# A change to a kernel

A Trainium2 kernel in raw Bass. Each change is traced through the code before it is run; then its result is given, and at the end why.

## The inputs

The reference program's inputs, by name, type and shape:

~~~text
x: float32 [2, 512, 128]
ctx_1024: float32 [2, 77, 128]
fside_BxSxS2_0: float32 [2, 512, 77]
mask_BxSxS2_ik1: int32 [2, 512, 77]
g_xattn: float32 [1]
g_ffn: float32 [1]
L0_xattn_wq_k: float32 [128, 128]
L0_xattn_wq_b: float32 [128]
L0_xattn_wk_k: float32 [128, 128]
L0_xattn_wk_b: float32 [128]
L0_xattn_wv_k: float32 [128, 128]
L0_xattn_wv_b: float32 [128]
L0_xattn_wo_k: float32 [128, 128]
L0_xattn_wo_b: float32 [128]
L0_ffn_ln_gamma: float32 [128]
L0_ffn_ln_beta: float32 [128]
L0_ffn_router_w: float32 [128, 8]
L0_ffn_gate_up_w: float32 [8, 128, 1024]
L0_ffn_down_w: float32 [8, 512, 128]
L0_ffn_shared_gate_up_w: float32 [128, 256]
L0_ffn_shared_down_w: float32 [128, 128]
~~~

## The kernel

This version passes the check below. Parts that the changes do not touch are left out, as marked.

~~~python
from contextlib import ExitStack
import concourse.bass as bass
from concourse import mybir
ALU = mybir.AluOpType
ACT = mybir.ActivationFunctionType
F32 = mybir.dt.float32
F32R = mybir.dt.float32r
BF16 = mybir.dt.bfloat16
I32 = mybir.dt.int32
U32 = mybir.dt.uint32
AX_X = mybir.AxisListType.X
def gated_block(nc, x, ctx_in, group_prob, mask, g_xattn, g_ffn, wq, bq, wk, bk, wv, bv, wo, bo,
                ln_gamma, ln_beta, router_w, gate_up_w, down_w, sh_gate_up_w, sh_down_w, out):
    P = 128
    B, S, D = x.shape
    S2 = ctx_in.shape[1]
    KP = S2 + S2 % 2
    H, DH = 16, D // 16
    G = 4
    HG = H // G
    TPB = S // P
    NT = B * TPB
    TOK = B * S
    E, F = down_w.shape[0], down_w.shape[1]
    FS = sh_down_w.shape[0]
    FC = F // P
    TOPK = 2
    PAIRS = TOPK * NT
    SLOT_TILES = TOK * TOPK // P + E - 1
    JC = SLOT_TILES + SLOT_TILES % 2
    EPS = 1e-5
    SP = 3 * P // G
    QU = 2 * P
    QSCALE = float(DH) ** -0.5
    assert D == P and FS == P and H == G * HG and HG * KP <= 512
# ... lines 36 to 39 left out
    normed_dram = nc.dram_tensor("normed_rows", (TOK, D), F32, kind="Internal").ap()
    chosen_dram = nc.dram_tensor("chosen_rows", (TOPK * TOK + SLOT_TILES * P, D), F32, kind="Internal").ap()
    with ExitStack() as ctx:
        def sb(name, shape, dt=F32):
            return ctx.enter_context(nc.sbuf_tensor(name, shape, dt))
        attention = ExitStack()
        def at(name, shape, dt=F32):
            return attention.enter_context(nc.sbuf_tensor(name, shape, dt))
        def sem(name):
            return ctx.enter_context(nc.semaphore(name))
        quad = ctx.enter_context(nc.psum_tensor("banks0to3", [P, 4, 512], F32))
        bank = [quad[:, i, :] for i in range(4)] + \
            [ctx.enter_context(nc.psum_tensor(f"bank{i}", [P, 512], F32))[:] for i in range(4, 8)]
# ... lines 53 to 56 left out
        router_sb = sb("router_sb", [P, E])
# ... lines 58 to 64 left out
        ones = sb("ones", [P, P], BF16)
        upto = sb("upto", [P, E, E])
        iota_i = sb("iota_i", [P, P], I32)
        iota_f = sb("iota_f", [P, P])
        row_i = sb("row_i", [P, PAIRS], I32)
        row_f = sb("row_f", [P, PAIRS])
        dump_i = sb("dump_i", [P, JC], I32)
        dump_f = sb("dump_f", [P, JC])
        neghalf = sb("neghalf", [P, NT])
        z_sb = sb("z_sb", [P, NT, D])
        zT = sb("zT", [P, TOK])
        tanh_g = sb("tanh_g", [P, 2])
        xb = sb("xb", [P, NT, D])
        x1 = sb("x1", [P, NT, D])
# ... lines 79 to 117 left out
        stats2 = sb("stats2", [P, NT, 6])
        meanvar2 = sb("meanvar2", [P, NT, 2])
        veps2 = sb("veps2", [P, NT])
        rstd2 = sb("rstd2", [P, NT])
        veps3 = sb("veps3", [P, NT])
        rstd3 = sb("rstd3", [P, NT])
        rr = sb("rr", [P, NT])
        z2 = z_sb
        x2T = zT
# ... lines 127 to 131 left out
        member = sb("member", [P, NT, E], BF16)
        gap = sb("gap", [P, NT])
        egap = sb("egap", [P, NT])
        egap1 = sb("egap1", [P, NT])
        wgt = sb("wgt", [P, TOPK, NT])
        wgt_g = sb("wgt_g", [P, TOPK, NT])
# ... lines 138 to 147 left out
        slot_i = sb("slot_i", [P, PAIRS], I32)
        sj_i = sb("sj_i", [P, PAIRS], I32)
        sr_i = sb("sr_i", [P, PAIRS], I32)
        sj_f = sb("sj_f", [P, PAIRS])
        sr_f = sb("sr_f", [P, PAIRS])
        hot_rt = sb("hot_r", [P, PAIRS, P], F32R)
        hot_r = hot_rt[:]
        hot_j = sb("hot_j", [P, PAIRS, JC])
        w_hi = sb("w_hi", [P, PAIRS], F32R)
        vals = sb("vals", [P, PAIRS, 4])
        hot_v = sb("hot_v", [P, PAIRS, 4, JC], F32R)
        row_l = sb("row_l", [P, JC])
        row_li = sb("row_li", [P, JC], I32)
        used = sb("used", [P, JC])
        gidx = sb("gidx", [P, JC], I32)
        sidx = sb("sidx", [P, JC], I32)
        wslot = sb("wslot", [P, JC])
# ... lines 165 to 170 left out
        sh_hT = sb("sh_hT", [P, TOK])
        base = sb("base", [P, NT, D])
# ... lines 173 to 195 left out
        def _(sp):
# ... lines 197 to 219 left out
            sp.dma_start(shgu_sb[:], sh_gate_up_w).then_inc(s["sh_in"], 16)
            sp.dma_start(shdown_sb[:], sh_down_w).then_inc(s["sh_in"], 16)
            for e in range(E):
                sp.dma_start(gu_sb[:, e * 2 * F:(e + 1) * 2 * F], gate_up_w[e]).then_inc(s["w_in"], 16)
                sp.dma_start(down_sb[:, e * FC * D:(e + 1) * FC * D].rearrange("p (c d) -> p c d", c=FC),
                             down_w[e].rearrange("(c p) d -> p c d", p=P)).then_inc(s["w_in"], 16)
            sp.wait_ge(s["z2_s"], NT)
            sp.dma_start(normed_dram.rearrange("(t p) d -> p t d", p=P), z2[:]).then_inc(s["z2_out"], 16)
            sp.wait_ge(s["scat_s"], 16 * SLOT_TILES)
            sp.dma_start(chosen[:], chosen_dram[0:TOPK * TOK, :].rearrange("(k t p) d -> p k t d", k=TOPK, p=P))\
                .then_inc(s["chosen_s"], 16)
            sp.wait_ge(s["result_s"], 1)
            sp.dma_start(out_tiles, result[:]).then_inc(s["out_s"], 16)
            sp.wait_ge(s["out_s"], 16)
        @block.gpsimd
        def _(pool):
# ... lines 236 to 242 left out
            for b in range(B):
                half = slice(b * TPB, (b + 1) * TPB)
                pool.wait_ge(s["veps_s"], b + 1)
                pool.tensor_tensor(rstd[:, half], veps[:, half], neghalf[:, half], ALU.pow).then_inc(s["rstd_s"], 1)
            pool.wait_ge(s["ident_s"], 1)
            pool.tensor_copy(ident_r[:], ident[:]).then_inc(s["identr_s"], 1)
            pool.memset(k_stack[:, :, :, :, S2:KP].bitcast(F32), 0.0).then_inc(s["kz_s"], 1)
            pool.memset(v_pad[:], 0.0).then_inc(s["vz_s"], 1)
            pool.iota(row_i[:], [[TOK, TOPK], [P, NT]], base=0, channel_multiplier=1).then_inc(s["iota_s"], 1)
            pool.iota(dump_i[:], [[P, JC]], base=TOPK * TOK, channel_multiplier=1).then_inc(s["iota_s"], 1)
            pool.memset(ones[:], 1.0).then_inc(s["const"], 1)
            pool.memset(earlier[:], 1.0).then_inc(s["const"], 1)
            pool.memset(upto[:], 1.0).then_inc(s["const"], 1)
# ... lines 256 to 276 left out
            for t in range(NT):
# ... lines 278 to 283 left out
                if t == 1:
                    pool.wait_ge(s["bog_s"], 1)
                    pool.wait_ge(s["x_in0"], 16)
                    pool.wait_ge(s["x_in1"], 16)
                    pool.tensor_tensor(xb[:], x_sb[:], bo_g[:].rearrange("p (a d) -> p a d", a=1).to_broadcast([P, NT, D]),
                                       ALU.add).then_inc(s["xb_s"], 1)
            pool.wait_ge(s["ve2_s"], 1)
            pool.tensor_tensor(rstd2[:], veps2[:], neghalf[:], ALU.pow).then_inc(s["rs2_s"], 1)
            pool.wait_ge(s["ve3_s"], 1)
            pool.tensor_tensor(rstd3[:], veps3[:], neghalf[:], ALU.pow).then_inc(s["rs3_s"], 1)
            pool.wait_ge(s["z2_out"], 16)
            pool.wait_ge(s["list_s"], 3)
            def gather(j):
                if j >= 2:
                    pool.wait_ge(s["xgT_ps"], j - 1)
                pool.indirect_dma_start(xg[:, j % 2, :], None, normed_dram,
                                        bass.IndirectOffsetOnAxis(ap=gidx[:, j:j + 1], axis=0))\
                    .then_inc(s[f"xg_s{j % 2}"], 16)
            def scatter(j):
                pool.wait_ge(s["yy_s"], j + 1)
                pool.indirect_dma_start(chosen_dram, bass.IndirectOffsetOnAxis(ap=sidx[:, j:j + 1], axis=0),
                                        y_all[:, j, :], None).then_inc(s["scat_s"], 16)
            for j in range(SLOT_TILES):
                gather(j)
# ... lines 308 to 315 left out
            def evac(dst, src):
                return act.activation(dst, src, ACT.Copy)
            def thrice(dst, src):
                return act.activation(dst[:], src[:].rearrange("p (g a r) -> p g a r", g=G, a=1)
                                      .to_broadcast([P, G, 3, P // G]), ACT.Copy)
# ... lines 321 to 336 left out
            def q_round(n):
                for g in range(G):
                    act.wait_ge(s["q_ps"], n * G + g + 1)
                    act.activation(q_stack[:, g, n * QU:(n + 1) * QU], bank[4 + g][0:SP, 0:QU],
                                   ACT.Identity, bias=bq_sb[:, g:g + 1]).then_inc(s["qhi_s"], 1)
# ... lines 342 to 345 left out
            def exp_tile(t):
                u = t % 2
                act.wait_ge(s["shift_s"], t + 1)
                if t >= 2:
                    act.wait_ge(s["prob_s"], t - 1)
                    act.wait_ge(s["sum_s"], t - 1)
                act.activation(expd[:, u], shifted[:, u], ACT.Exp).then_inc(s["exp_s"], 1)
# ... lines 353 to 384 left out
            def silu_tile(j, u):
                act.wait_ge(s["clip_s"], j + 1)
                act.activation(silu[:, u], gate[:, u], ACT.Silu).then_inc(s["silu_s"], 1)
            def hidT_tile(j, u):
                act.wait_ge(s["hT_ps"], j + 1)
                evac(hidT[:, u], bank[6]).then_inc(s["hT_s"], 1)
            def y_tile(j, u):
                act.wait_ge(s["yy_ps"], j + 1)
                act.activation(y_all[:, bass.ds(j, 1), :].rearrange("p a d -> p (a d)"), bank[7][:, 0:D],
                               ACT.Copy, scale=wslot[:, bass.ds(j, 1)]).then_inc(s["yy_s"], 1)
# ... lines 395 to 411 left out
        def _(pe):
# ... lines 413 to 417 left out
            def rows_transposed(b):
                pe.wait_ge(s["z_s"], TPB * (b + 1))
                for t in range(TPB):
                    m = pe.transpose(bank[b][:, t * P:(t + 1) * P], z_sb[:, b * TPB + t, :], ident[:])
                m.then_inc(s["zT_ps"], 1)
# ... lines 423 to 445 left out
            def values():
                pe.wait_ge(s["v_in"], 32)
                pe.wait_ge(s["qlo_s"], G + 1)
                pe.wait_ge(s["qhi_s"], G + 1)
                for b in range(B):
                    m = pe.matmul(bank[4][0:S2, b * D:(b + 1) * D], ctxT[:, b, :], wv_sb[:], start=True, stop=True)
                m.then_inc(s["v_ps"], 1)
# ... lines 453 to 477 left out
            def attend(t):
                b, u = t // TPB, t % 2
                pe.wait_ge(s["prob_s"], t + 1)
                if t == 0:
                    pe.wait_ge(s["v_s"], B * HG)
                    pe.wait_ge(s["qlo_s"], TOK // QU * G)
                    pe.wait_ge(s["qhi_s"], TOK // QU * G)
                def turn(i):
                    k = HG * t + i
                    if k >= 2:
                        pe.wait_ge(s["pt_sb"], k - 1)
                    for g in range(G):
                        m = pe.transpose(bank[4 + i % 2][0:S2, g * P:(g + 1) * P], prob[:, u, G * g + i, :], ident[:])
                    m.then_inc(s["pt_ps"], 1)
                def weigh(i):
                    pe.wait_ge(s["pt_sb"], HG * t + i + 1)
                    if i == 0 and t >= 2:
                        pe.wait_ge(s["x1_s"], t - 1)
                    for g in range(G):
                        m = pe.matmul(bank[6 + u][32 * g:32 * g + 32, 0:P],
                                      v_pad[:, b, g, i].rearrange("p a d -> p (a d)"), probT[0:S2, u, i, g, :],
                                      start=(i == 0), stop=(i == HG - 1))
                    return m
                turn(0)
                turn(1)
                for i in range(HG):
                    m = weigh(i)
                    if i + 2 < HG:
                        turn(i + 2)
                    elif i + 2 == HG and t + 3 < NT:
                        scores(t + 3)
                m.then_inc(s["o_ps"], 1)
                pe.wait_ge(s["rwide_s"], t + 1)
                pe.transpose(bank[6 + u][:, P:2 * P], rsum_wide[:, u].rearrange("p h d -> p (h d)"), ident[:])\
                    .then_inc(s["r_ps"], 1)
            def project(t):
                pe.wait_ge(s["att_s"], t + 1)
                if t == 0:
                    pe.wait_ge(s["small_in"], 32)
                pe.matmul(bank[6 + t % 2][:, 2 * P:2 * P + D], attT[:, t % 2], wo_sb[:], start=True, stop=True).then_inc(s["y_ps"], 1)
# ... lines 518 to 524 left out
                    attend(t - 2)
                if t >= 3:
                    project(t - 3)
            for b in range(B):
                pe.wait_ge(s["z2_s"], TPB * (b + 1))
                for t in range(TPB):
                    m = pe.transpose(bank[b][:, t * P:(t + 1) * P], z2[:, b * TPB + t, :], ident[:])
                m.then_inc(s["x2_ps"], 1)
            for t in range(NT):
                if t % TPB == 0:
                    pe.wait_ge(s["x2_s"], t // TPB + 1)
                m = pe.matmul(bank[2][:, t * E:(t + 1) * E], x2T[:, t * P:(t + 1) * P], router_sb[:],
                              start=True, stop=True)
            m.then_inc(s["log_ps"], 1)
            pe.wait_ge(s["sh_in"], 32)
            pe.wait_ge(s["x2_s"], B)
            for b in range(B):
                pe.matmul(bank[b], shgu_sb[:, 0:FS], x2T[:, b * S:(b + 1) * S], start=True, stop=True)
                pe.matmul(bank[4 + b], shgu_sb[:, FS:2 * FS], x2T[:, b * S:(b + 1) * S], start=True, stop=True)\
                    .then_inc(s["shg_ps"], 1)
            pe.wait_ge(s["member_s"], 1)
            rank = bank[3][:, 0:NT * E]
            for t in range(NT - 1):
                n = NT - 1 - t
                pe.matmul(bank[3][:, (t + 1) * E:NT * E], ones[:], member[:, t:t + 1, :].to_broadcast([P, n, E]),
                          start=(t == 0), stop=False, skip_group_check=True)
            m = pe.matmul(rank, earlier[:], member[:].rearrange("p t e -> p (t e)"), start=False, stop=True,
                          skip_group_check=True)
            m.then_inc(s["rank_ps"], 1)
            for t in range(NT):
                m = pe.matmul(bank[6][:, 0:E], ones[:], member[:, t, :], start=(t == 0), stop=(t == NT - 1))
            m.then_inc(s["cnt_ps"], 1)
            pe.wait_ge(s["hotr_s"], 1)
            pe.wait_ge(s["vals_s"], 1)
            for n in range(PAIRS):
                m = pe.matmul(bank[7][:, 0:4 * JC], hot_r[:, n, :], hot_v[:, n].rearrange("p v j -> p (v j)"),
                              start=(n == 0), stop=(n == PAIRS - 1))
            m.then_inc(s["list_ps"], 1)
            for b in range(B):
                pe.wait_ge(s["shh_s"], b + 1)
                for t in range(TPB):
                    m = pe.matmul(bank[b][:, t * D:(t + 1) * D], sh_hT[:, (b * TPB + t) * P:(b * TPB + t + 1) * P],
                                  shdown_sb[:], start=True, stop=True)
                m.then_inc(s["shd_ps"], 1)
            def rows_tile(j, u, nth):
                pe.wait_ge(s[f"xg_s{u}"], nth * 16)
                if not isinstance(j, int) or j > 0:
                    pe.wait_ge(s["xgT_s"], j)
                pe.transpose(bank[0][:, 0:P], xg[:, u], ident[:]).then_inc(s["xgT_ps"], 1)
            def gate_up_tile(j, u):
                e = pe.value_load(exp_i[0:1, bass.ds(j, 1)], min_val=0, max_val=E - 1)
                pe.wait_ge(s["xgT_s"], j + 1)
                if not isinstance(j, int) or j > 1:
                    pe.wait_ge(s["hid_s"], j - 1)
                pe.matmul(bank[2 + u], xgT[:, u], gu_sb[:, bass.ds(e * (2 * F), F)], start=True, stop=True)\
                    .then_inc(s["gu_ps"], 1)
                pe.matmul(bank[4 + u], xgT[:, u], gu_sb[:, bass.ds(e * (2 * F) + F, F)], start=True, stop=True)\
                    .then_inc(s["gu_ps"], 1)
            def hidden_tile(j, u):
                pe.wait_ge(s["hid_s"], j + 1)
                if not isinstance(j, int) or j > 0:
                    pe.wait_ge(s["hT_s"], j)
                for c in range(FC):
                    m = pe.transpose(bank[6][:, c * P:(c + 1) * P], hid[:, u, c * P:(c + 1) * P], ident[:])
                m.then_inc(s["hT_ps"], 1)
            def down_tile(j, u):
                e = pe.value_load(exp_i[0:1, bass.ds(j, 1)], min_val=0, max_val=E - 1)
                pe.wait_ge(s["hT_s"], j + 1)
                if not isinstance(j, int) or j > 0:
                    pe.wait_ge(s["yy_s"], j)
                for c in range(FC):
                    m = pe.matmul(bank[7][:, 0:D], hidT[:, u, c * P:(c + 1) * P],
                                  down_sb[:, bass.ds(e * (FC * D) + c * D, D)], start=(c == 0), stop=(c == FC - 1))
                m.then_inc(s["yy_ps"], 1)
            pe.wait_ge(s["w_in"], 16 * 2 * E)
            pe.wait_ge(s["expert_s"], 1)
            pe.wait_ge(s["base_s"], NT)
            pe.wait_ge(s["list_s"], 3)
            rows_tile(0, 0, 1)
            rows_tile(1, 1, 1)
            gate_up_tile(0, 0)
            rows_tile(2, 0, 2)
            gate_up_tile(1, 1)
            hidden_tile(0, 0)
            rows_tile(3, 1, 2)
            gate_up_tile(2, 0)
            hidden_tile(1, 1)
            down_tile(0, 0)
            with pe.Fori(0, (SLOT_TILES - 5) // 2) as i:
                for v in range(2):
                    rows_tile(i * 2 + (4 + v), v % 2, i + 3)
# ... lines 616 to 627 left out
        def _(dve):
            steps = [0]
            def step(ins):
                steps[0] += 1
                ins.then_inc(s["dstep"], 1)
                dve.wait_ge(s["dstep"], steps[0])
            def layer_stats(b):
                dve.wait_ge(s[f"x_in{b}"], 16)
                tiles = range(b * TPB, (b + 1) * TPB)
                for t in tiles:
                    dve.bn_stats(stats[:, t, :], x_sb[:, t, :]).then_inc(s["stats_s"], 1)
                for t in tiles:
                    dve.wait_ge(s["stats_s"], t + 1)
                    dve.bn_aggr(meanvar[:, t, :], stats[:, t, :]).then_inc(s["mv_s"], 1)
                dve.wait_ge(s["mv_s"], TPB * (b + 1))
                half = slice(b * TPB, (b + 1) * TPB)
                dve.tensor_scalar(veps[:, half], meanvar[:, half, 1], EPS, None, ALU.add).then_inc(s["veps_s"], 1)
            def normalised(b):
                dve.wait_ge(s["rstd_s"], b + 1)
                for t in range(b * TPB, (b + 1) * TPB):
                    dve.tensor_scalar(z_sb[:, t, :], x_sb[:, t, :], meanvar[:, t, 0:1], rstd[:, t:t + 1],
                                      ALU.subtract, ALU.mult).then_inc(s["z_s"], 1)
# ... lines 650 to 678 left out
            def q_low(n):
                mid = slice(P // G, 2 * P // G)
                for g in range(G):
                    dve.wait_ge(s["qhi_s"], n * G + g + 1)
                    q_mid = q_stack[mid, g, n * QU:(n + 1) * QU]
                    dve.scalar_tensor_tensor(out=q_mid, in0=bank[4 + g][mid, 0:QU],
                                             scalar=bq_sb[mid, g:g + 1], in1=q_mid.bitcast(F32), op0=ALU.add,
                                             op1=ALU.subtract).then_inc(s["qlo_s"], 1)
            def values_padded():
                dve.wait_ge(s["v_ps"], 1)
                dve.wait_ge(s["v_in"], 32)
                dve.wait_ge(s["vz_s"], 1)
                for b in range(B):
                    for i in range(HG):
                        dve.tensor_tensor(
                            v_pad[:, b, :, i, i, :],
                            bank[4][0:S2, b * D:(b + 1) * D].rearrange("p (g i d) -> p g i d", g=G, i=HG)[:, :, i, :],
                            bv_sb[:].rearrange("p (g i d) -> p g i d", g=G, i=HG)[:, :, i, :], ALU.add)\
                            .then_inc(s["v_s"], 1)
            q_low(0)
            def soft_sum(t):
                u = t % 2
                dve.wait_ge(s["exp_s"], t + 1)
                dve.tensor_reduce(sums[:, u, :], expd[:, u], AX_X, ALU.add).then_inc(s["sum_s"], 1)
                dve.wait_ge(s["sum_s"], t + 1)
                dve.reciprocal(rsum[:, u, :], sums[:, u, :]).then_inc(s["rsum_s"], 1)
                dve.wait_ge(s["rsum_s"], t + 1)
                if t >= 2:
                    dve.wait_ge(s["r_ps"], t - 1)
                dve.tensor_copy(rsum_wide[:, u], rsum[:, u, :].rearrange("p (h a) -> p h a", a=1)
                                .to_broadcast([P, H, DH])).then_inc(s["rwide_s"], 1)
            def normalise(t):
                u = t % 2
                dve.wait_ge(s["r_sb"], t + 1)
                if t >= 2:
                    dve.wait_ge(s["y_ps"], t - 1)
                dve.tensor_tensor(attT[:, u], bank[6 + u][:, 0:P], rsumT[:, u], ALU.mult).then_inc(s["att_s"], 1)
            def residual(t):
                dve.wait_ge(s["y_ps"], t + 1)
                if t == 0:
                    dve.wait_ge(s["xb_s"], 1)
                dve.scalar_tensor_tensor(out=x1[:, t, :], in0=bank[6 + t % 2][:, 2 * P:2 * P + D], scalar=tanh_g[:, 0:1], in1=xb[:, t, :],
                                         op0=ALU.mult, op1=ALU.add).then_inc(s["x1_s"], 1)
            def stats_2(t):
                dve.wait_ge(s["x1_s"], t + 1)
                dve.bn_stats(stats2[:, t, :], x1[:, t, :]).then_inc(s["st2_s"], 1)
            score_view = quad[:, :, 0:HG * KP].rearrange("p g (i k) -> p g i k", i=HG)[:, :, :, 0:S2]
            def by_group(ap):
                return ap.rearrange("p (g i) k -> p g i k", g=G)
            for t in range(NT + 4):
                u = t % 2
                if t < NT:
                    if t == 2:
# ... lines 732 to 754 left out
                    normalise(t - 3)
                if 1 <= t < NT + 1:
                    soft_sum(t - 1)
            stats_2(NT - 1)
            for t in range(NT):
                dve.wait_ge(s["st2_s"], t + 1)
                dve.bn_aggr(meanvar2[:, t, :], stats2[:, t, :]).then_inc(s["mv2_s"], 1)
            dve.wait_ge(s["mv2_s"], NT)
            dve.tensor_scalar(veps2[:], meanvar2[:, :, 1], EPS, None, ALU.add).then_inc(s["ve2_s"], 1)
            dve.wait_ge(s["rs2_s"], 1)
            step(dve.tensor_tensor(rr[:], rstd2[:], rstd2[:], ALU.mult))
            step(dve.tensor_tensor(rr[:], rr[:], meanvar2[:, :, 1], ALU.mult))
            dve.tensor_scalar(veps3[:], rr[:], EPS, None, ALU.add).then_inc(s["ve3_s"], 1)
            dve.wait_ge(s["ve3_s"], 1)
            dve.wait_ge(s["rs3_s"], 1)
            step(dve.tensor_tensor(rr[:], rstd2[:], rstd3[:], ALU.mult))
            for t in range(NT):
                dve.tensor_scalar(z2[:, t, :], x1[:, t, :], meanvar2[:, t, 0:1], rr[:, t:t + 1],
                                  ALU.subtract, ALU.mult).then_inc(s["z2_s"], 1)
            dve.wait_ge(s["iota_s"], 4)
            dve.tensor_copy(iota_f[:], iota_i[:])
            dve.tensor_copy(row_f[:], row_i[:])
            step(dve.tensor_copy(dump_f[:], dump_i[:]))
            dve.wait_ge(s["log_ps"], 1)
            step(dve.tensor_copy(logit[:], bank[2][:, 0:NT * E].rearrange("p (t e) -> p t e", t=NT)))
            for t in range(NT):
                m = dve.max(best[:, t, :], logit[:, t, :])
# ... lines 782 to 791 left out
                                      ALU.is_equal)
            step(m)
            dve.tensor_tensor(member[:], onehot[:, 0], onehot[:, 1], ALU.add).then_inc(s["member_s"], 1)
            for b in range(B):
                dve.wait_ge(s["shg_ps"], b + 1)
                dve.tensor_scalar(sh_gate[:, b * S:(b + 1) * S], bank[b], -10.0, 10.0, ALU.max, ALU.min)\
                    .then_inc(s["shc_s"], 1)
            dve.wait_ge(s["egap_s"], 1)
            step(dve.tensor_scalar(egap1[:], egap[:], 1.0, None, ALU.add))
            step(dve.reciprocal(wgt[:, 0, :], egap1[:]))
            step(dve.tensor_tensor(wgt[:, 1, :], wgt[:, 0, :], egap[:], ALU.mult))
            step(dve.tensor_scalar(wgt_g[:], wgt[:], tanh_g[:, 1:2], None, ALU.mult))
            step(dve.tensor_copy(w_hi[:], wgt_g[:].rearrange("p k t -> p (k t)")))
            dve.wait_ge(s["cnt_ps"], 1)
            step(dve.tensor_scalar(cnt_i[:], bank[6][:, 0:E], float(P - 1), None, ALU.add))
            step(dve.tensor_scalar(tiles_i[:], cnt_i[:], 7, None, ALU.logical_shift_right))
            step(dve.tensor_copy(tiles_f[:], tiles_i[:]))
            dve.wait_ge(s["const"], 7)
            step(dve.tensor_tensor(tiles_sq[:], upto[:], tiles_f[:].rearrange("p (a e) -> p a e", a=1)
                                   .to_broadcast([P, E, E]), ALU.mult))
            step(dve.tensor_reduce(tiles_incl[:], tiles_sq[:], AX_X, ALU.add))
            step(dve.tensor_tensor(tiles_excl[:], tiles_incl[:], tiles_f[:], ALU.subtract))
            step(dve.tensor_scalar(start[:], tiles_excl[:], float(P), None, ALU.mult))
            dve.wait_ge(s["rank_ps"], 1)
            step(dve.tensor_tensor(slot_te[:], bank[3][:, 0:NT * E].rearrange("p (t e) -> p t e", t=NT),
                                   start[:].rearrange("p (a e) -> p a e", a=1).to_broadcast([P, NT, E]), ALU.add))
            for k in range(TOPK):
# ... lines 819 to 821 left out
            step(dve.tensor_copy(slot_i[:], slot_f[:]))
            dve.tensor_scalar(sj_i[:], slot_i[:], 7, None, ALU.logical_shift_right)
            step(dve.tensor_scalar(sr_i[:], slot_i[:], P - 1, None, ALU.bitwise_and))
            dve.tensor_copy(sj_f[:], sj_i[:])
            step(dve.tensor_copy(sr_f[:], sr_i[:]))
            dve.tensor_copy(vals[:, :, 0], row_f[:])
            dve.memset(vals[:, :, 1], 1.0)
            dve.tensor_copy(vals[:, :, 2], w_hi[:].bitcast(F32))
            dve.tensor_tensor(vals[:, :, 3], wgt_g[:].rearrange("p k t -> p (k t)"), w_hi[:].bitcast(F32), ALU.subtract)
            dve.tensor_tensor(hot_r, iota_f[:].rearrange("p (a r) -> p a r", a=1).to_broadcast([P, PAIRS, P]),
                              sr_f[:].rearrange("p (n a) -> p n a", a=1).to_broadcast([P, PAIRS, P]), ALU.is_equal)\
                .then_inc(s["hotr_s"], 1)
            step(dve.tensor_tensor(hot_j[:], iota_f[:, 0:JC].rearrange("p (a j) -> p a j", a=1).to_broadcast([P, PAIRS, JC]),
                                   sj_f[:].rearrange("p (n a) -> p n a", a=1).to_broadcast([P, PAIRS, JC]), ALU.is_equal))
            dve.tensor_tensor(hot_v[:], hot_j[:].rearrange("p n (a j) -> p n a j", a=1).to_broadcast([P, PAIRS, 4, JC]),
                              vals[:].rearrange("p n (v a) -> p n v a", a=1).to_broadcast([P, PAIRS, 4, JC]), ALU.mult)\
                .then_inc(s["vals_s"], 1)
            step(dve.tensor_tensor(past[:], tiles_incl[:].rearrange("p (a e) -> p a e", a=1).to_broadcast([P, JC, E]),
                                   iota_f[:, 0:JC].rearrange("p (j a) -> p j a", a=1).to_broadcast([P, JC, E]),
                                   ALU.is_le))
            step(dve.tensor_reduce(exp_f[:], past[:], AX_X, ALU.add))
            step(dve.tensor_scalar(exp_c[:], exp_f[:], float(E - 1), None, ALU.min))
            dve.tensor_copy(exp_i[:], exp_c[:]).then_inc(s["expert_s"], 1)
            dve.wait_ge(s["list_ps"], 1)
            step(dve.tensor_copy(row_l[:], bank[7][:, 0:JC]))
            dve.tensor_tensor(used[:], bank[7][:, JC:2 * JC], dump_f[:], ALU.mult)
            step(dve.tensor_copy(row_li[:], row_l[:]))
            dve.tensor_scalar(gidx[:], row_li[:], TOK - 1, None, ALU.bitwise_and).then_inc(s["list_s"], 1)
            step(dve.tensor_tensor(used[:], dump_f[:], used[:], ALU.subtract))
            dve.tensor_tensor(sidx[:], row_l[:], used[:], ALU.add).then_inc(s["list_s"], 1)
            step(dve.tensor_copy(wslot[:], bank[7][:, 2 * JC:3 * JC]))
            dve.tensor_tensor(wslot[:], bank[7][:, 3 * JC:4 * JC], wslot[:], ALU.add).then_inc(s["list_s"], 1)
            for b in range(B):
                c = slice(b * S, (b + 1) * S)
                dve.wait_ge(s["shsilu_s"], b + 1)
                dve.tensor_tensor(sh_hT[:, c], bank[4 + b], sh_silu[:, c], ALU.mult).then_inc(s["shh_s"], 1)
            for t in range(NT):
                b = t // TPB
                dve.wait_ge(s["shd_ps"], b + 1)
                dve.scalar_tensor_tensor(out=base[:, t, :], in0=bank[b][:, (t % TPB) * D:(t % TPB + 1) * D],
                                         scalar=tanh_g[:, 1:2], in1=x1[:, t, :], op0=ALU.mult, op1=ALU.add)\
                    .then_inc(s["base_s"], 1)
            def rows_copy(j, u):
                dve.wait_ge(s["xgT_ps"], j + 1)
                if not isinstance(j, int) or j > 1:
                    dve.wait_ge(s["gu_ps"], (j - 1) * 2)
                dve.tensor_scalar(xgT[:, u], bank[0][:, 0:P], col_sb[:, 0:1], col_sb[:, 1:2], ALU.mult, ALU.add)\
                    .then_inc(s["xgT_s"], 1)
            def clip_tile(j, u):
                dve.wait_ge(s["gu_ps"], j * 2 + 1)
                if not isinstance(j, int) or j > 1:
                    dve.wait_ge(s["silu_s"], j - 1)
                dve.tensor_scalar(gate[:, u], bank[2 + u], -10.0, 10.0, ALU.max, ALU.min).then_inc(s["clip_s"], 1)
            def hid_tile(j, u):
                dve.wait_ge(s["silu_s"], j + 1)
                dve.wait_ge(s["gu_ps"], j * 2 + 2)
                if not isinstance(j, int) or j > 1:
                    dve.wait_ge(s["hT_ps"], j - 1)
                dve.tensor_tensor(hid[:, u], bank[4 + u], silu[:, u], ALU.mult).then_inc(s["hid_s"], 1)
# ... lines 881 to 899 left out
_INS = ['x', 'ctx_1024', 'fside_BxSxS2_0', 'mask_BxSxS2_ik1', 'g_xattn', 'g_ffn', 'L0_xattn_wq_k', 'L0_xattn_wq_b',
# ... lines 901 to 903 left out
def kernel(**inputs):
# ... lines 905 to 910 left out
    for name in _INS:
        a = _np.ascontiguousarray(inputs[name])
        arrays[f"in_{name}_dram"] = a
        args.append(nc.dram_tensor(f"in_{name}_dram", a.shape, _mybir.dt.from_np(a.dtype), kind="ExternalInput").ap())
    shape = inputs["x"].shape
    args.append(nc.dram_tensor("out_0_dram", shape, _mybir.dt.float32, kind="ExternalOutput").ap())
# ... lines 917 to 920 left out
~~~

## The check

Each version is built for the chip and then run in the instruction-level simulator with its race detector on. The run must end, and the outputs must be finite and agree with the reference within bounds. A version can fail by a data race, a semaphore race, a deadlock, NaN or inf, wrong values, a read of memory that it has not written, or a refusal by the build. The simulator fills memory that was never written with NaN and refuses most reads of bytes that still belong to an earlier tile.

## Change 1, to the kernel above

~~~diff
--- before.py
+++ after.py
@@ -29,6 +29,7 @@
     SLOT_TILES = TOK * TOPK // P + E - 1
     JC = SLOT_TILES + SLOT_TILES % 2
     EPS = 1e-5
+    NV = 5
     SP = 3 * P // G
     QU = 2 * P
     QSCALE = float(DH) ** -0.5
@@ -66,8 +67,9 @@
         upto = sb("upto", [P, E, E])
         iota_i = sb("iota_i", [P, P], I32)
         iota_f = sb("iota_f", [P, P])
-        row_i = sb("row_i", [P, PAIRS], I32)
-        row_f = sb("row_f", [P, PAIRS])
+        iota_b = sb("iota_b", [P, P], BF16)
+        part_col = sb("part_col", [P, PAIRS], I32)
+        tile_row = sb("tile_row", [P, PAIRS], I32)
         dump_i = sb("dump_i", [P, JC], I32)
         dump_f = sb("dump_f", [P, JC])
         neghalf = sb("neghalf", [P, NT])
@@ -118,9 +120,6 @@
         stats2 = sb("stats2", [P, NT, 6])
         meanvar2 = sb("meanvar2", [P, NT, 2])
         veps2 = sb("veps2", [P, NT])
-        rstd2 = sb("rstd2", [P, NT])
-        veps3 = sb("veps3", [P, NT])
-        rstd3 = sb("rstd3", [P, NT])
         rr = sb("rr", [P, NT])
         z2 = z_sb
         x2T = zT
@@ -148,17 +147,16 @@
         slot_i = sb("slot_i", [P, PAIRS], I32)
         sj_i = sb("sj_i", [P, PAIRS], I32)
         sr_i = sb("sr_i", [P, PAIRS], I32)
-        sj_f = sb("sj_f", [P, PAIRS])
-        sr_f = sb("sr_f", [P, PAIRS])
-        hot_rt = sb("hot_r", [P, PAIRS, P], F32R)
-        hot_r = hot_rt[:]
-        hot_j = sb("hot_j", [P, PAIRS, JC])
-        w_hi = sb("w_hi", [P, PAIRS], F32R)
-        vals = sb("vals", [P, PAIRS, 4])
-        hot_v = sb("hot_v", [P, PAIRS, 4, JC], F32R)
-        row_l = sb("row_l", [P, JC])
+        sj_b = sb("sj_b", [P, PAIRS], BF16)
+        sr_b = sb("sr_b", [P, PAIRS], BF16)
+        hot_r = sb("hot_r", [P, PAIRS, P], BF16)
+        hot_j = sb("hot_j", [P, PAIRS, JC], BF16)
+        w_rest = sb("w_rest", [P, 2, PAIRS])
+        vals = sb("vals", [P, PAIRS, NV], BF16)
+        hot_v = sb("hot_v", [P, PAIRS, NV, JC], BF16)
+        lists = sb("lists", [P, NV, JC])
         row_li = sb("row_li", [P, JC], I32)
-        used = sb("used", [P, JC])
+        unused = sb("unused", [P, JC])
         gidx = sb("gidx", [P, JC], I32)
         sidx = sb("sidx", [P, JC], I32)
         wslot = sb("wslot", [P, JC])
@@ -223,8 +221,10 @@
                 sp.dma_start(gu_sb[:, e * 2 * F:(e + 1) * 2 * F], gate_up_w[e]).then_inc(s["w_in"], 16)
                 sp.dma_start(down_sb[:, e * FC * D:(e + 1) * FC * D].rearrange("p (c d) -> p c d", c=FC),
                              down_w[e].rearrange("(c p) d -> p c d", p=P)).then_inc(s["w_in"], 16)
-            sp.wait_ge(s["z2_s"], NT)
-            sp.dma_start(normed_dram.rearrange("(t p) d -> p t d", p=P), z2[:]).then_inc(s["z2_out"], 16)
+            for b in range(B):
+                half = slice(b * TPB, (b + 1) * TPB)
+                sp.wait_ge(s["z2_s"], TPB * (b + 1))
+                sp.dma_start(normed_dram.rearrange("(t p) d -> p t d", p=P)[:, half], z2[:, half]).then_inc(s["z2_out"], 16)
             sp.wait_ge(s["scat_s"], 16 * SLOT_TILES)
             sp.dma_start(chosen[:], chosen_dram[0:TOPK * TOK, :].rearrange("(k t p) d -> p k t d", k=TOPK, p=P))\
                 .then_inc(s["chosen_s"], 16)
@@ -248,8 +248,9 @@
             pool.tensor_copy(ident_r[:], ident[:]).then_inc(s["identr_s"], 1)
             pool.memset(k_stack[:, :, :, :, S2:KP].bitcast(F32), 0.0).then_inc(s["kz_s"], 1)
             pool.memset(v_pad[:], 0.0).then_inc(s["vz_s"], 1)
-            pool.iota(row_i[:], [[TOK, TOPK], [P, NT]], base=0, channel_multiplier=1).then_inc(s["iota_s"], 1)
-            pool.iota(dump_i[:], [[P, JC]], base=TOPK * TOK, channel_multiplier=1).then_inc(s["iota_s"], 1)
+            pool.iota(part_col[:], [[0, PAIRS]], base=0, channel_multiplier=1).then_inc(s["iota_s"], 1)
+            pool.iota(tile_row[:], [[TOK, TOPK], [P, NT]], base=TOPK * TOK, channel_multiplier=0).then_inc(s["iota_s"], 1)
+            pool.iota(dump_i[:], [[P, JC]], base=2 * TOPK * TOK, channel_multiplier=1).then_inc(s["iota_s"], 1)
             pool.memset(ones[:], 1.0).then_inc(s["const"], 1)
             pool.memset(earlier[:], 1.0).then_inc(s["const"], 1)
             pool.memset(upto[:], 1.0).then_inc(s["const"], 1)
@@ -287,12 +288,12 @@
                     pool.wait_ge(s["x_in1"], 16)
                     pool.tensor_tensor(xb[:], x_sb[:], bo_g[:].rearrange("p (a d) -> p a d", a=1).to_broadcast([P, NT, D]),
                                        ALU.add).then_inc(s["xb_s"], 1)
-            pool.wait_ge(s["ve2_s"], 1)
-            pool.tensor_tensor(rstd2[:], veps2[:], neghalf[:], ALU.pow).then_inc(s["rs2_s"], 1)
-            pool.wait_ge(s["ve3_s"], 1)
-            pool.tensor_tensor(rstd3[:], veps3[:], neghalf[:], ALU.pow).then_inc(s["rs3_s"], 1)
-            pool.wait_ge(s["z2_out"], 16)
-            pool.wait_ge(s["list_s"], 3)
+            for b in range(B):
+                half = slice(b * TPB, (b + 1) * TPB)
+                pool.wait_ge(s["ve2_s"], b + 1)
+                pool.tensor_tensor(rr[:, half], veps2[:, half], neghalf[:, half], ALU.pow).then_inc(s["rr_s"], 1)
+            pool.wait_ge(s["z2_out"], 16 * B)
+            pool.wait_ge(s["list_s"], 1)
             def gather(j):
                 if j >= 2:
                     pool.wait_ge(s["xgT_ps"], j - 1)
@@ -301,6 +302,8 @@
                     .then_inc(s[f"xg_s{j % 2}"], 16)
             def scatter(j):
                 pool.wait_ge(s["yy_s"], j + 1)
+                if j == 0:
+                    pool.wait_ge(s["list_s"], 2)
                 pool.indirect_dma_start(chosen_dram, bass.IndirectOffsetOnAxis(ap=sidx[:, j:j + 1], axis=0),
                                         y_all[:, j, :], None).then_inc(s["scat_s"], 16)
             for j in range(SLOT_TILES):
@@ -525,24 +528,29 @@
                     attend(t - 2)
                 if t >= 3:
                     project(t - 3)
-            for b in range(B):
+            def logits(b):
                 pe.wait_ge(s["z2_s"], TPB * (b + 1))
                 for t in range(TPB):
                     m = pe.transpose(bank[b][:, t * P:(t + 1) * P], z2[:, b * TPB + t, :], ident[:])
                 m.then_inc(s["x2_ps"], 1)
-            for t in range(NT):
-                if t % TPB == 0:
-                    pe.wait_ge(s["x2_s"], t // TPB + 1)
-                m = pe.matmul(bank[2][:, t * E:(t + 1) * E], x2T[:, t * P:(t + 1) * P], router_sb[:],
-                              start=True, stop=True)
-            m.then_inc(s["log_ps"], 1)
-            pe.wait_ge(s["sh_in"], 32)
-            pe.wait_ge(s["x2_s"], B)
-            for b in range(B):
+                pe.wait_ge(s["x2_s"], b + 1)
+                for t in range(b * TPB, (b + 1) * TPB):
+                    m = pe.matmul(bank[2][:, t * E:(t + 1) * E], x2T[:, t * P:(t + 1) * P], router_sb[:],
+                                  start=True, stop=True)
+                m.then_inc(s["log_ps"], 1)
+            def shared_up(b):
+                if b == 0:
+                    pe.wait_ge(s["sh_in"], 32)
                 pe.matmul(bank[b], shgu_sb[:, 0:FS], x2T[:, b * S:(b + 1) * S], start=True, stop=True)
                 pe.matmul(bank[4 + b], shgu_sb[:, FS:2 * FS], x2T[:, b * S:(b + 1) * S], start=True, stop=True)\
                     .then_inc(s["shg_ps"], 1)
+            logits(0)
+            shared_up(0)
+            logits(1)
             pe.wait_ge(s["member_s"], 1)
+            for t in range(NT):
+                m = pe.matmul(bank[6][:, 0:E], ones[:], member[:, t, :], start=(t == 0), stop=(t == NT - 1))
+            m.then_inc(s["cnt_ps"], 1)
             rank = bank[3][:, 0:NT * E]
             for t in range(NT - 1):
                 n = NT - 1 - t
@@ -551,19 +559,19 @@
             m = pe.matmul(rank, earlier[:], member[:].rearrange("p t e -> p (t e)"), start=False, stop=True,
                           skip_group_check=True)
             m.then_inc(s["rank_ps"], 1)
-            for t in range(NT):
-                m = pe.matmul(bank[6][:, 0:E], ones[:], member[:, t, :], start=(t == 0), stop=(t == NT - 1))
-            m.then_inc(s["cnt_ps"], 1)
+            shared_up(1)
             pe.wait_ge(s["hotr_s"], 1)
             pe.wait_ge(s["vals_s"], 1)
             for n in range(PAIRS):
-                m = pe.matmul(bank[7][:, 0:4 * JC], hot_r[:, n, :], hot_v[:, n].rearrange("p v j -> p (v j)"),
+                m = pe.matmul(bank[7][:, 0:NV * JC], hot_r[:, n, :], hot_v[:, n].rearrange("p v j -> p (v j)"),
                               start=(n == 0), stop=(n == PAIRS - 1))
             m.then_inc(s["list_ps"], 1)
             for b in range(B):
                 pe.wait_ge(s["shh_s"], b + 1)
+                if b == 0:
+                    pe.wait_ge(s["shc_s"], B)
                 for t in range(TPB):
-                    m = pe.matmul(bank[b][:, t * D:(t + 1) * D], sh_hT[:, (b * TPB + t) * P:(b * TPB + t + 1) * P],
+                    m = pe.matmul(bank[(1, 6)[b]][:, t * D:(t + 1) * D], sh_hT[:, (b * TPB + t) * P:(b * TPB + t + 1) * P],
                                   shdown_sb[:], start=True, stop=True)
                 m.then_inc(s["shd_ps"], 1)
             def rows_tile(j, u, nth):
@@ -598,17 +606,17 @@
                 m.then_inc(s["yy_ps"], 1)
             pe.wait_ge(s["w_in"], 16 * 2 * E)
             pe.wait_ge(s["expert_s"], 1)
-            pe.wait_ge(s["base_s"], NT)
-            pe.wait_ge(s["list_s"], 3)
             rows_tile(0, 0, 1)
             rows_tile(1, 1, 1)
             gate_up_tile(0, 0)
             rows_tile(2, 0, 2)
             gate_up_tile(1, 1)
+            pe.wait_ge(s["base_s"], NT)
             hidden_tile(0, 0)
             rows_tile(3, 1, 2)
             gate_up_tile(2, 0)
             hidden_tile(1, 1)
+            pe.wait_ge(s["list_s"], 1)
             down_tile(0, 0)
             with pe.Fori(0, (SLOT_TILES - 5) // 2) as i:
                 for v in range(2):
@@ -725,6 +733,19 @@
             score_view = quad[:, :, 0:HG * KP].rearrange("p g (i k) -> p g i k", i=HG)[:, :, :, 0:S2]
             def by_group(ap):
                 return ap.rearrange("p (g i) k -> p g i k", g=G)
+            def variance_2(b):
+                half = slice(b * TPB, (b + 1) * TPB)
+                for t in range(b * TPB, (b + 1) * TPB):
+                    dve.wait_ge(s["st2_s"], t + 1)
+                    dve.bn_aggr(meanvar2[:, t, :], stats2[:, t, :]).then_inc(s["mv2_s"], 1)
+                dve.wait_ge(s["mv2_s"], TPB * (b + 1))
+                dve.tensor_scalar(veps2[:, half], meanvar2[:, half, 1], 1.0 + EPS, EPS * EPS, ALU.mult, ALU.add)\
+                    .then_inc(s["ve2_s"], 1)
+            def normalised_2(b):
+                dve.wait_ge(s["rr_s"], b + 1)
+                for t in range(b * TPB, (b + 1) * TPB):
+                    dve.tensor_scalar(z2[:, t, :], x1[:, t, :], meanvar2[:, t, 0:1], rr[:, t:t + 1],
+                                      ALU.subtract, ALU.mult).then_inc(s["z2_s"], 1)
             for t in range(NT + 4):
                 u = t % 2
                 if t < NT:
@@ -755,27 +776,21 @@
                     normalise(t - 3)
                 if 1 <= t < NT + 1:
                     soft_sum(t - 1)
+                if t == NT:
+                    dve.wait_ge(s["iota_s"], 5)
+                    dve.tensor_copy(iota_f[:], iota_i[:])
+                    dve.tensor_copy(iota_b[:], iota_i[:])
+                    dve.tensor_copy(vals[:, :, 0], part_col[:])
+                    dve.tensor_copy(vals[:, :, 1], tile_row[:])
+                    step(dve.tensor_copy(dump_f[:], dump_i[:]))
+                if t == NT + 1:
+                    variance_2(0)
+                if t == NT + 2:
+                    normalised_2(0)
             stats_2(NT - 1)
-            for t in range(NT):
-                dve.wait_ge(s["st2_s"], t + 1)
-                dve.bn_aggr(meanvar2[:, t, :], stats2[:, t, :]).then_inc(s["mv2_s"], 1)
-            dve.wait_ge(s["mv2_s"], NT)
-            dve.tensor_scalar(veps2[:], meanvar2[:, :, 1], EPS, None, ALU.add).then_inc(s["ve2_s"], 1)
-            dve.wait_ge(s["rs2_s"], 1)
-            step(dve.tensor_tensor(rr[:], rstd2[:], rstd2[:], ALU.mult))
-            step(dve.tensor_tensor(rr[:], rr[:], meanvar2[:, :, 1], ALU.mult))
-            dve.tensor_scalar(veps3[:], rr[:], EPS, None, ALU.add).then_inc(s["ve3_s"], 1)
-            dve.wait_ge(s["ve3_s"], 1)
-            dve.wait_ge(s["rs3_s"], 1)
-            step(dve.tensor_tensor(rr[:], rstd2[:], rstd3[:], ALU.mult))
-            for t in range(NT):
-                dve.tensor_scalar(z2[:, t, :], x1[:, t, :], meanvar2[:, t, 0:1], rr[:, t:t + 1],
-                                  ALU.subtract, ALU.mult).then_inc(s["z2_s"], 1)
-            dve.wait_ge(s["iota_s"], 4)
-            dve.tensor_copy(iota_f[:], iota_i[:])
-            dve.tensor_copy(row_f[:], row_i[:])
-            step(dve.tensor_copy(dump_f[:], dump_i[:]))
-            dve.wait_ge(s["log_ps"], 1)
+            variance_2(1)
+            normalised_2(1)
+            dve.wait_ge(s["log_ps"], B)
             step(dve.tensor_copy(logit[:], bank[2][:, 0:NT * E].rearrange("p (t e) -> p t e", t=NT)))
             for t in range(NT):
                 m = dve.max(best[:, t, :], logit[:, t, :])
@@ -792,26 +807,31 @@
                                       ALU.is_equal)
             step(m)
             dve.tensor_tensor(member[:], onehot[:, 0], onehot[:, 1], ALU.add).then_inc(s["member_s"], 1)
-            for b in range(B):
+            def shared_clip(b):
                 dve.wait_ge(s["shg_ps"], b + 1)
                 dve.tensor_scalar(sh_gate[:, b * S:(b + 1) * S], bank[b], -10.0, 10.0, ALU.max, ALU.min)\
                     .then_inc(s["shc_s"], 1)
+            weights = wgt_g[:].rearrange("p k t -> p (k t)")
             dve.wait_ge(s["egap_s"], 1)
             step(dve.tensor_scalar(egap1[:], egap[:], 1.0, None, ALU.add))
-            step(dve.reciprocal(wgt[:, 0, :], egap1[:]))
-            step(dve.tensor_tensor(wgt[:, 1, :], wgt[:, 0, :], egap[:], ALU.mult))
-            step(dve.tensor_scalar(wgt_g[:], wgt[:], tanh_g[:, 1:2], None, ALU.mult))
-            step(dve.tensor_copy(w_hi[:], wgt_g[:].rearrange("p k t -> p (k t)")))
+            dve.reciprocal(wgt[:, 0, :], egap1[:])
             dve.wait_ge(s["cnt_ps"], 1)
             step(dve.tensor_scalar(cnt_i[:], bank[6][:, 0:E], float(P - 1), None, ALU.add))
+            dve.tensor_tensor(wgt[:, 1, :], wgt[:, 0, :], egap[:], ALU.mult)
             step(dve.tensor_scalar(tiles_i[:], cnt_i[:], 7, None, ALU.logical_shift_right))
+            dve.tensor_scalar(wgt_g[:], wgt[:], tanh_g[:, 1:2], None, ALU.mult)
             step(dve.tensor_copy(tiles_f[:], tiles_i[:]))
             dve.wait_ge(s["const"], 7)
+            dve.tensor_copy(vals[:, :, 2], weights)
             step(dve.tensor_tensor(tiles_sq[:], upto[:], tiles_f[:].rearrange("p (a e) -> p a e", a=1)
                                    .to_broadcast([P, E, E]), ALU.mult))
+            dve.tensor_tensor(w_rest[:, 0, :], weights, vals[:, :, 2], ALU.subtract)
             step(dve.tensor_reduce(tiles_incl[:], tiles_sq[:], AX_X, ALU.add))
+            dve.tensor_copy(vals[:, :, 3], w_rest[:, 0, :])
             step(dve.tensor_tensor(tiles_excl[:], tiles_incl[:], tiles_f[:], ALU.subtract))
+            dve.tensor_tensor(w_rest[:, 1, :], w_rest[:, 0, :], vals[:, :, 3], ALU.subtract)
             step(dve.tensor_scalar(start[:], tiles_excl[:], float(P), None, ALU.mult))
+            dve.tensor_copy(vals[:, :, 4], w_rest[:, 1, :])
             dve.wait_ge(s["rank_ps"], 1)
             step(dve.tensor_tensor(slot_te[:], bank[3][:, 0:NT * E].rearrange("p (t e) -> p t e", t=NT),
                                    start[:].rearrange("p (a e) -> p a e", a=1).to_broadcast([P, NT, E]), ALU.add))
@@ -822,35 +842,33 @@
             step(dve.tensor_copy(slot_i[:], slot_f[:]))
             dve.tensor_scalar(sj_i[:], slot_i[:], 7, None, ALU.logical_shift_right)
             step(dve.tensor_scalar(sr_i[:], slot_i[:], P - 1, None, ALU.bitwise_and))
-            dve.tensor_copy(sj_f[:], sj_i[:])
-            step(dve.tensor_copy(sr_f[:], sr_i[:]))
-            dve.tensor_copy(vals[:, :, 0], row_f[:])
-            dve.memset(vals[:, :, 1], 1.0)
-            dve.tensor_copy(vals[:, :, 2], w_hi[:].bitcast(F32))
-            dve.tensor_tensor(vals[:, :, 3], wgt_g[:].rearrange("p k t -> p (k t)"), w_hi[:].bitcast(F32), ALU.subtract)
-            dve.tensor_tensor(hot_r, iota_f[:].rearrange("p (a r) -> p a r", a=1).to_broadcast([P, PAIRS, P]),
-                              sr_f[:].rearrange("p (n a) -> p n a", a=1).to_broadcast([P, PAIRS, P]), ALU.is_equal)\
-                .then_inc(s["hotr_s"], 1)
-            step(dve.tensor_tensor(hot_j[:], iota_f[:, 0:JC].rearrange("p (a j) -> p a j", a=1).to_broadcast([P, PAIRS, JC]),
-                                   sj_f[:].rearrange("p (n a) -> p n a", a=1).to_broadcast([P, PAIRS, JC]), ALU.is_equal))
-            dve.tensor_tensor(hot_v[:], hot_j[:].rearrange("p n (a j) -> p n a j", a=1).to_broadcast([P, PAIRS, 4, JC]),
-                              vals[:].rearrange("p n (v a) -> p n v a", a=1).to_broadcast([P, PAIRS, 4, JC]), ALU.mult)\
+            dve.tensor_copy(sj_b[:], sj_i[:])
+            step(dve.tensor_copy(sr_b[:], sr_i[:]))
+            dve.tensor_tensor(hot_j[:], iota_b[:, 0:JC].rearrange("p (a j) -> p a j", a=1).to_broadcast([P, PAIRS, JC]),
+                              sj_b[:].rearrange("p (n a) -> p n a", a=1).to_broadcast([P, PAIRS, JC]), ALU.is_equal)
+            step(dve.tensor_tensor(hot_r[:], iota_b[:].rearrange("p (a r) -> p a r", a=1).to_broadcast([P, PAIRS, P]),
+                                   sr_b[:].rearrange("p (n a) -> p n a", a=1).to_broadcast([P, PAIRS, P]), ALU.is_equal))
+            dve.tensor_tensor(hot_v[:], hot_j[:].rearrange("p n (a j) -> p n a j", a=1).to_broadcast([P, PAIRS, NV, JC]),
+                              vals[:].rearrange("p n (v a) -> p n v a", a=1).to_broadcast([P, PAIRS, NV, JC]), ALU.mult)\
                 .then_inc(s["vals_s"], 1)
+            shared_clip(0)
+            shared_clip(1)
+            dve.wait_ge(s["list_ps"], 1)
+            step(dve.tensor_copy(lists[:], bank[7][:, 0:NV * JC].rearrange("p (v j) -> p v j", v=NV)))
+            step(dve.tensor_tensor(row_li[:], lists[:, 0, :], lists[:, 1, :], ALU.add))
+            dve.tensor_scalar(gidx[:], row_li[:], TOK - 1, None, ALU.bitwise_and).then_inc(s["list_s"], 1)
+            step(dve.scalar_tensor_tensor(out=unused[:], in0=lists[:, 1, :], scalar=0.0, in1=dump_f[:],
+                                          op0=ALU.is_equal, op1=ALU.mult))
+            dve.scalar_tensor_tensor(out=sidx[:], in0=row_li[:], scalar=-float(TOPK * TOK), in1=unused[:],
+                                     op0=ALU.add, op1=ALU.add).then_inc(s["list_s"], 1)
+            step(dve.tensor_tensor(wslot[:], lists[:, 2, :], lists[:, 3, :], ALU.add))
+            dve.tensor_tensor(wslot[:], wslot[:], lists[:, 4, :], ALU.add).then_inc(s["list_s"], 1)
             step(dve.tensor_tensor(past[:], tiles_incl[:].rearrange("p (a e) -> p a e", a=1).to_broadcast([P, JC, E]),
                                    iota_f[:, 0:JC].rearrange("p (j a) -> p j a", a=1).to_broadcast([P, JC, E]),
                                    ALU.is_le))
             step(dve.tensor_reduce(exp_f[:], past[:], AX_X, ALU.add))
             step(dve.tensor_scalar(exp_c[:], exp_f[:], float(E - 1), None, ALU.min))
             dve.tensor_copy(exp_i[:], exp_c[:]).then_inc(s["expert_s"], 1)
-            dve.wait_ge(s["list_ps"], 1)
-            step(dve.tensor_copy(row_l[:], bank[7][:, 0:JC]))
-            dve.tensor_tensor(used[:], bank[7][:, JC:2 * JC], dump_f[:], ALU.mult)
-            step(dve.tensor_copy(row_li[:], row_l[:]))
-            dve.tensor_scalar(gidx[:], row_li[:], TOK - 1, None, ALU.bitwise_and).then_inc(s["list_s"], 1)
-            step(dve.tensor_tensor(used[:], dump_f[:], used[:], ALU.subtract))
-            dve.tensor_tensor(sidx[:], row_l[:], used[:], ALU.add).then_inc(s["list_s"], 1)
-            step(dve.tensor_copy(wslot[:], bank[7][:, 2 * JC:3 * JC]))
-            dve.tensor_tensor(wslot[:], bank[7][:, 3 * JC:4 * JC], wslot[:], ALU.add).then_inc(s["list_s"], 1)
             for b in range(B):
                 c = slice(b * S, (b + 1) * S)
                 dve.wait_ge(s["shsilu_s"], b + 1)
@@ -858,7 +876,7 @@
             for t in range(NT):
                 b = t // TPB
                 dve.wait_ge(s["shd_ps"], b + 1)
-                dve.scalar_tensor_tensor(out=base[:, t, :], in0=bank[b][:, (t % TPB) * D:(t % TPB + 1) * D],
+                dve.scalar_tensor_tensor(out=base[:, t, :], in0=bank[(1, 6)[b]][:, (t % TPB) * D:(t % TPB + 1) * D],
                                          scalar=tanh_g[:, 1:2], in1=x1[:, t, :], op0=ALU.mult, op1=ALU.add)\
                     .then_inc(s["base_s"], 1)
             def rows_copy(j, u):
~~~

### Trace

**Step 1. The hunks in order.**
- Constants: `NV = 5` is added.
- SBUF: `row_i`/`row_f` become `iota_b`, `part_col`, `tile_row`; `rstd2`, `veps3`, `rstd3` go; the selection buffers become BF16 (`sj_b`, `sr_b`, `hot_r`, `hot_j`, `vals`, `hot_v`); `w_rest`, `lists`, `unused` arrive.
- SP: the `normed_dram` store is split in two, each +16 on `z2_out`.
- Pool: three iotas replace two; one pow per half into `rr`, signalling `rr_s`; gathers wait `list_s` 1, scatter 0 waits 2.
- PE: `logits(b)` and `shared_up(b)` are interleaved; counts go before ranks; the list matmul is `NV * JC` wide in bank 7; shared down moves to banks 1 and 6; the `base_s` and `list_s` waits move later.
- - DVE: `variance_2(0)`, `normalised_2(0)`, and the iota copies move inside the loop; the weight split is interleaved with the tile counts; clips move after `hot_v`; the list decode and `exp_i` are reordered.

**Step 2. Sizes.** `pe.matmul(bank[b], ..., x2T[:, b * S:(b + 1) * S]` fills a 512-column bank, so S = 512 and TPB = 4. `x_in0`, `x_in1` and `logits(1)` give B = 2, so NT = 8, TOK = 1024 and PAIRS = 16.

**Step 3. Is the merged variance right?** The old product is (v+e)·(v/(v+e)+e) = v(1+e)+e². The new line is `1.0 + EPS, EPS * EPS, ALU.mult, ALU.add`, then power −0.5. The two are equal.

**Step 4. Can `variance_2(0)` at t = 9 stall the loop?** It needs `st2_s` at 4, so tiles 0 to 3 of x1. The lines in the loop that call `residual` and `stats_2` are left out. The final `stats_2(NT - 1)` after a loop of NT + 4 trips fits a lag of five, which puts tile 4 at t = 9. Nothing printed contradicts it. At t = 10 the wait is `rr_s` 1, which Pool raises after `ve2_s` 1. Pool's earlier `xb` work precedes any x1, so there is no cycle there. The second half takes values 2 and 2.

The table that creates `rr_s` is in left-out lines, so nothing is concluded about it.

**Step 5. Row numbers in BF16.** `tile_row` holds 2048 + 1024k + 128t, at most 3968 = 31·128, which fits an 8-bit significand. `part_col` is at most 127. A used slot gives `row_li` = 2048 + 1024k + 128t + p; masking with 1023 gives 128t + p; subtracting 2048 gives the scatter row. An unused slot has `lists[:, 1]` = 0, so `unused` = 4096 + 128j + p and `sidx` = 2048 + 128j + p, inside `chosen_dram`. The values hold. `iota_s` goes from 4 to 5 for one more iota, which matches.

**Step 6. The interleaved weight chain.** The Trainium skill's VectorE page says the `DRAIN` after every DVE op does not make a same-engine read-after-write safe. Each dependent pair therefore needs a wait between its members. `wgt[:, 0]` is followed by stepped `cnt_i` before `wgt[:, 1]`; then stepped `tiles_i` comes before `wgt_g`, `tiles_f` before `vals[:, :, 2]`, `tiles_sq` before `w_rest[:, 0, :]`, `tiles_incl` before `vals[:, :, 3]`, `tiles_excl` before `w_rest[:, 1, :]`, and `start` before `vals[:, :, 4]`. The stepped instruction follows the writer on a strict FIFO engine, and DVE waits on its completion. Every pair is separated.

**Step 7. Banks on PE.**
- Bank 0: `logits(0)` writes it; `x2_s` 1 is waited before `shared_up(0)` rewrites it. `rows_tile(0, ...)` follows the wait `shc_s` ≥ B, so the clip has read it.
- Bank 1: shared down for b = 0 waits `shc_s` 2 too.
- Bank 2: logits are read after `log_ps` reaches B = 2.
- Bank 6: counts are read by `cnt_i` before `hot_v`, so `vals_s` orders shared down for b = 1; `hidden_tile(0, 0)` waits `base_s`.
- Banks 4 and 5: `gate_up_tile` comes after `shh_s` 2.
- Bank 7: `list_s` 1 comes after the stepped `lists` copy, and PE waits it before `down_tile(0, 0)`.

No unordered pair shows in the printed lines. `wslot` is written before `base` on DVE, with steps between, and PE waits `base_s` 8 before `hidden_tile(0, 0)`, so ACT's `y_tile` sees it.

**Step 8. Who meets each PE wait before the list matmul?** The lines are `pe.wait_ge(s["hotr_s"], 1)`, then `pe.wait_ge(s["vals_s"], 1)`. The second is met by `hot_v`'s `.then_inc(s["vals_s"], 1)`. For the first, the old writer of `hot_r` ended in `.then_inc(s["hotr_s"], 1)`, and the diff removes that line. The new writer is `step(dve.tensor_tensor(hot_r[:], iota_b[:]...` and the only increment in `step` is `ins.then_inc(s["dstep"], 1)`. Could another added line raise `hotr_s`? In order: `hot_j` carries nothing, `hot_r` raises `dstep`, `hot_v` raises `vals_s`, the clips raise `shc_s`. None does. No other printed instruction on any engine names `hotr_s`. It counted the one `hot_r` write, so it stays at 0 and the wait stays in PE.

**Step 9. What follows from PE stopping there.** PE executes `shared_up(1)` first, so `shg_ps` reaches 2 and DVE gets past both clips. DVE then waits `list_ps` 1, which only the matmul behind the `hotr_s` wait raises. `gidx` is never written, so `list_s` stays 0 and Pool stops at `pool.wait_ge(s["list_s"], 1)`. No scatter runs, SP stops at `scat_s`, and `result_s` is never raised. The engines stand still.

**Step 10. Remaining place.** The clips now follow DVE's wait on `egap_s`. Whether ACT computes `egap` before its shared silu is in left-out lines, so that stays undecided. It could only add a second hang.

**Step 11. Weighing.** Values, banks and DVE dependencies hold in the printed code. The orphaned `hotr_s` wait is met on every schedule and stops PE, then DVE, Pool and SP. The operands look legal, so the build should go through. The forecast is a deadlock at the list matmul.

Verdict before the run: it deadlocks (chance of passing: 4 in 100).

### Result

The version deadlocked.

~~~text
DeadlockException: Deadlock detected!
simulate(): machine quiescent with 17 timeline(s) still parked — deadlock:
  core 0 I-1216: parked on SemWait { wait: SyncWait { sync_type: semaphore, id: 152, ant_name: Some("hotr_s"), wait_mode: sem_ge_imm, wait_value: Some(1), wait_reg: None }, receive_overhead_ns: 12 }
  core 0 I-174: parked on SemWait { wait: SyncWait { sync_type: semaphore, id: 189, ant_name: Some("list_s"), wait_mode: sem_ge_imm, wait_value: Some(1), wait_reg: None }, receive_overhead_ns: 8 }
  core 0 I-2169: parked on SemWait { wait: SyncWait { sync_type: semaphore, id: 188, ant_name: Some("list_ps"), wait_mode: sem_ge_imm, wait_value: Some(1), wait_reg: None }, receive_overhead_ns: 7 }
[cut]
~~~

## Trying a fix

Step 8 found this fault: the diff removed the only increment of `hotr_s`, on which I-1216 is parked for 1. The `list_ps` wait of I-2169 and the `list_s` wait of I-174 follow as step 9 says. The message is cut after three of 17 timelines.

~~~diff
--- before.py
+++ after.py
@@ -561,5 +561,4 @@
             m.then_inc(s["rank_ps"], 1)
             shared_up(1)
-            pe.wait_ge(s["hotr_s"], 1)
             pe.wait_ge(s["vals_s"], 1)
             for n in range(PAIRS):
~~~

`step` makes DVE wait for `hot_r` to complete before it issues `hot_v`, so `vals_s` at 1 already covers both matmul operands and the orphaned wait is not needed. PE can then raise `list_ps`, and DVE can raise `list_s`. The new risk is the tail, which has not run yet: left-out waits in ACT, the BF16 list decode, and the reused banks 1 and 6. The printed code orders these, so a pass is likely. Chance of passing: 88 in 100.

The patched version passed the check.

The run confirms that `vals_s` suffices; the patched version was not run on a chip. The patch cures the fault and gives up no overlap, since the list matmuls needed `vals_s` anyway. Giving the `hot_r` write `.then_inc(s["hotr_s"], 1)` and a DVE wait on it instead of `step` should also serve by the printed code; that was not run. "The printed code orders these" is false for the left-out waits in ACT; there the forecast guessed.

## Why change 1 failed

The rule comes from the code: a `wait_ge` ends only if some instruction raises its semaphore that far. In the passing kernel the old `hot_r` write ended in `.then_inc(s["hotr_s"], 1)`, which met PE's wait.

A chip would hang too: the Trainium skill's page on debugging hangs lists unsatisfiable semaphore waits as a cause (not run there).

The trace in hindsight. Step 8 decided it, and step 9 foresaw the parked waits on `list_ps` and `list_s`; both hold.

The doubt in step 10, whether the clips behind `egap_s` could hang, is settled: DVE reaches its `list_ps` wait only after `egap_s` and both clips, and the patched version keeps that order. Step 4 inferred the lag of `stats_2`, whose calls in the loop are in left-out lines, and left the creation of `rr_s` open; the run got past both. In step 11, the `hotr_s` wait that "is met on every schedule" is reached on every schedule, not satisfied. The values in steps 3 and 5 and the bank orders in step 7 agree with the patched version passing, as far as the simulator goes.

To carry over. When a change removes an increment, or swaps an instruction's own `.then_inc` for a helper that raises another semaphore, search every engine for waits that still count on the old one. Before dropping such a wait, check that the waits which remain before the read already imply that the write is complete.
